# A change to a kernel

A Trainium2 kernel in raw Bass. Each change is traced through the code before it is run; then its result is given, and at the end why.

## The inputs

From the reference program:

~~~python
kernel_name = 'mk_decoder_preln_d1_seqx_r8_3d5442'
~~~

The reference program's inputs, by name, type and shape:

~~~text
x: float32 [4, 256, 256]
ctx_2048: float32 [4, 64, 256]
itok_BxS_0_1023: int32 [4, 256]
L0_attn_W: float32 [8, 256, 256]
L0_xattn_W_kvc: float32 [256, 64]
L0_xattn_W_dq: float32 [256, 96]
L0_xattn_W_uq: float32 [96, 2048]
L0_xattn_W_qr: float32 [96, 1024]
L0_xattn_W_uk: float32 [64, 2048]
L0_xattn_W_kr: float32 [64, 64]
L0_xattn_W_uv: float32 [64, 2048]
L0_xattn_W_o: float32 [2048, 256]
L0_ffn_w1: float32 [704, 256]
L0_ffn_w2: float32 [704, 256]
L0_ffn_w3: float32 [256, 704]
~~~

## The kernel

This version passes the check below. Parts that the changes do not touch are left out, as marked.

~~~python
from contextlib import ExitStack
import numpy as np
import concourse.bass as bass
from concourse import mybir
F32 = mybir.dt.float32
F16 = mybir.dt.float16
BF16 = mybir.dt.bfloat16
I32 = mybir.dt.int32
U32 = mybir.dt.uint32
ALU = mybir.AluOpType
ACT = mybir.ActivationFunctionType
AX = mybir.AxisListType
P = 128
B, S, D = 4, 256, 256
T = B * S
NT = T // P
# ... lines 17 to 19 left out
L = 8
LK = 64
H, HD, R = 16, 128, 64
QC, KVC = 96, 64
LOOKBACK = 8
F = 704
FJ = (F + P - 1) // P
# ... lines 27 to 32 left out
TOTALS = (slice(0, 2), slice(2, 4), slice(4, 6), slice(6, L))
# ... lines 34 to 37 left out
def build(nc, x, w_attn, ident16, ident32, ctxT, seg, w_kvc, w_dq, w_ukqT, w_qr, w_uvT, w_kr, w_o, w12, w3, rope_q, rope_k,
          key_index, neg_eye, out):
    with ExitStack() as ctx:
        def sb(name, shape, dt):
            return ctx.enter_context(nc.sbuf_tensor(name, shape, dt))
        def ps(name, shape, dt):
            return ctx.enter_context(nc.psum_tensor(name, shape, dt))
        def sem(name):
            return ctx.enter_context(nc.semaphore(name))
        xs = sb("xs", [P, NT, D], F32)
        arena_a = sb("arena_a", [P, L * KD * D], F32)
        arena_o = sb("arena_o", [P, H * D], F32)
        arena_u = sb("arena_u", [P, 2 * H * HD], F32)
        stack_w_f32 = arena_a[:, :].rearrange("p (l c) -> p l c", l=L)
        rotary_q = [a[:, :].rearrange("p (n m s) -> p n m s", n=2, s=S) for a in (arena_a, arena_o)]
        wo = arena_o[:, :].rearrange("p (h d) -> p h d", h=H)
        hidden_parts0 = arena_o[:, 0:FJ * 512].bitcast(F16).rearrange("p (n j t) -> p n j t", n=2, j=FJ)
        probs = [arena_u[:, n * H * LK:(n + 1) * H * LK].rearrange("p (h k) -> p h k", h=H) for n in (3, 2)]
        probs_T = [arena_u[:, n * H * LK:(n + 1) * H * LK] for n in (0, 1)]
        arena_k = sb("arena_k", [P, KD * 2 * F + FJ * D], F32)
        wkvc = sb("wkvc", [P, KD, 2 * KVC], F32)
        wdq = sb("wdq", [P, KD, QC], F32)
        wqr = sb("wqr", [QC, H * R], F32)
        wkr = sb("wkr", [KVC, 2, 2 * R], F32)
        cos_sin_q = sb("cos_sin_q", [P, 2, S], F32)
        cos_sin_k = sb("cos_sin_k", [P, 4, LK], F32)
        key_middle = sb("key_middle", [P, 1], F32)
        neg_eye_sb = sb("neg_eye_sb", [P, 8 * LK], BF16)
        masked = sb("masked", [P, T], BF16)
        id32 = sb("id32", [P, P], F32)
# ... lines 68 to 74 stand in the diff
        srec = sb("srec", [P, 2, H], F32)
        ff_sums = sb("ff_sums", [P, 4], F32)
        ff_scales = sb("ff_scales", [P, 4], F32)
        ff_upper = sb("ff_upper", [P, 4], F32)
        ff_lower = sb("ff_lower", [P, 4], F32)
        stack_w = sb("stack_w", [P, L, KD, D], F16)
        stack_below = sb("stack_below", [P, KD * D], F16)
        id16 = sb("id16", [P, P], F16)
        ones = sb("ones", [P, P], F32)
# ... lines 84 to 87 left out
        stats = sb("stats", [P, NT, 6], F32)
        row_mean_var = sb("row_mean_var", [P, NT, 2], F32)
        rstd = sb("rstd", [P, NT], F32)
# ... lines 91 to 99 left out
        peak_sum = sb("peak_sum", [P, NT], F32)
        peak_total = sb("peak_total", [P, NT], F32)
        round_factor = sb("round_factor", [P, NT], F32)
        floor_recip = sb("floor_recip", [P, NT], F32)
        product_scale = sb("product_scale", [P, NT], F32)
        above_magic = sb("above_magic", [P, NT, D], F32)
        w3_buffer = sb("w3_buffer", [P, FJ * D], F16)
        row_high = sb("row_high", [P, NT, D], F16)
        row_low = sb("row_low", [P, NT, D], F16)
        rows_T = sb("rows_T", [P, NT, 4 * P], F16)
        def part(arena, start, *dims):
            size = int(np.prod(dims))
            v = arena[:, start:start + size]
            if len(dims) == 2:
                v = v.rearrange("p (a b) -> p a b", a=dims[0])
            return v
# ... lines 116 to 126 stand in the diff
        stack_w_flat = stack_w[:, :, :, :].rearrange("p l k d -> p (l k d)")
        ff_w12_ternary = part(stack_w_flat, 0, KD, 2 * F)
        ff_w3_ternary = part(w3_buffer, 0, FJ, D)
        ff_below = above_magic[:, :, :].rearrange("p i d -> p (i d)")[:, 0:FJ * D // 2].bitcast(F16)
        segs = row_high[:, :, :].rearrange("p i d -> p (i d)").bitcast(I32)
        seg_distance = row_low[:, :, :].rearrange("p i d -> p (i d)").bitcast(F32)
        above_halves = above_magic[:, :, :].rearrange("p i d -> p (i d)").bitcast(F16).rearrange("p (i d n) -> p i d n", i=NT, n=2)
        int_rows_T = rows_T[:, :, 0:KD * P]
        wake = stack_below[:]
        gate_tanh = part(arena_u, 0, 2, 512)
        hidden = part(arena_u, 3 * H * LK, 2, 512)
        banks = [ps(f"bank{n}", [P, 512], F32) for n in range(8)]
        def bank(n):
            return banks[n][:, :]
        def tile_product(i):
            return bank(i // G % 2)[:, D * (i % G):D * (i % G) + D]
        def turn_bank(g):
            return bank(3 if g == 1 else 2)
        def turned_rows(g):
            return turn_bank(g).bitcast(F16).rearrange("p (j c) -> p j c", j=G)
# ... lines 147 to 156 left out
        mask_ready = sem("mask_ready")
        queryside_in = sem("queryside_in")
# ... lines 159 to 166 stand in the diff
        rot_in = sem("rot_in")
        krot_ready = sem("krot_ready")
# ... lines 169 to 172 left out
        queries_normed = sem("queries_normed")
# ... lines 174 to 176 left out
        latent_copied = sem("latent_copied")
# ... lines 178 to 181 left out
        scores_shifted = sem("scores_shifted")
# ... lines 183 to 188 left out
        attn_added = sem("attn_added")
        ff_thresholds_ready = sem("ff_thresholds_ready")
# ... lines 191 to 193 left out
        ff_totals_ready = sem("ff_totals_ready")
# ... lines 195 to 210 left out
        stack_thresholds_ready = sem("stack_thresholds_ready")
# ... lines 212 to 228 left out
        half = lambda h: slice(LK * (h % 2), LK * (h % 2) + LK)
# ... lines 230 to 232 left out
        hidden_parts = [hidden_parts0, arena_a[:, 0:FJ * 512].bitcast(F16).rearrange("p (n j t) -> p n j t", n=2, j=FJ)]
        SCALE = 1.0 / float(np.sqrt(np.float32(HD + R)))
# ... lines 235 to 241 stand in the diff
        KEY_STEPS = FIRST_VALUES + VALUES
        TOTALS_BANK = (4, 5, 4, 4)
# ... lines 244 to 249 stand in the diff
            return bank((4 if n == FIRST_KEYS + 1 else 6) + e)
# ... lines 251 to 269 stand in the diff
            def load_x(g):
                sp.dma_start(xs[:, G * g:G * g + G, :], x.rearrange("(i p) d -> p i d", p=P)[:, G * g:G * g + G, :]).then_inc(x_in[g], 16)
# ... lines 272 to 286 left out
            sp.dma_start(uvT, w_uvT).then_inc(uv_in, 16)
            for n in range(2):
                sp.dma_start(wo[:, H // 2 * n:H // 2 * (n + 1), :], w_o[:, H // 2 * n:H // 2 * (n + 1), :]).then_inc(w_o_in, 16)
# ... lines 290 to 294 left out
            sp.wait_ge(key_step_done, FIRST_VALUES)
            sp.dma_start(ff_w12, w12).then_inc(ff_in, 16)
            sp.dma_start(ff_w3[:, 0:FJ - 1, :], w3[:, 0:FJ - 1, :]).then_inc(ff_in, 16)
            sp.dma_start(ff_w3[0:F - (FJ - 1) * P, FJ - 1, :], w3[0:F - (FJ - 1) * P, FJ - 1, :]).then_inc(ff_in, 16)
            for i in range(NT):
                sp.wait_ge(rows_ready, i + 1)
                sp.dma_start(out[P * i:P * (i + 1), :], xs[:, i, :]).then_inc(rows_out, 16)
            sp.wait_ge(rows_out, 16 * NT)
        @block.scalar
        def _(act):
# ... lines 305 to 313 left out
            def deviations(n):
                act.wait_ge(var_ready, n + 1)
                nc.scalar.activation(row_std[:, NORMS[n]], row_var[:, NORMS[n]], ACT.Ln).then_inc(log_ready, 1)
                act.wait_ge(log_ready, n + 1)
                nc.scalar.activation(rstd[:, NORMS[n]], row_std[:, NORMS[n]], ACT.Exp, scale=-0.5).then_inc(root_ready, 1)
            def key_copy(n):
                act.wait_ge(key_step_done, n + 1)
                n = key_work(n)
                if n < FIRST_KEYS:
                    last = nc.scalar.copy(key_factors[:, 4 * n:4 * n + 4, :], bank(6 + n)[:, 0:4 * QC].rearrange("p (m c) -> p m c", m=4))
                elif n < FIRST_VALUE_FACTORS:
                    for e in range(2):
                        h = 4 * (n - FIRST_KEYS) + e
                        last = nc.scalar.copy(absorbed_keys[:, :, h:h + 3:2, :].rearrange("q b m k -> q m b k"),
                                              absorbed_bank(n, e)[0:QC, :].rearrange("q (m b k) -> q m b k", m=2, b=B))
                elif n < FIRST_VALUES:
# ... lines 330 to 347 stand in the diff
            def round_rows(h, s):
                q, g = s // 2, 2 * h + s % 2
# ... lines 350 to 354 left out
            def high_halves(g):
                act.wait_ge(dequantised[g], 1)
                for i in range(G * g, G * g + G):
                    last = nc.scalar.copy(row_high[:, i, :], above_magic[:, i, :])
                last.then_inc(high_ready[g], 1)
            def copy_halves(g):
                act.wait_ge(turned[g], HALVED + 1)
                nc.scalar.copy(rows_T[:, G * g:G * g + G, :].bitcast(U32), turned_rows(g).bitcast(U32)).then_inc(turned_copied[g], 1)
# ... lines 363 to 370 left out
            def copy_query_rows(b):
                act.wait_ge(queriesT_done, b + 1)
                nc.scalar.copy(query_rows_T(b).rearrange("p k (i t) -> p i k t", i=2),
                               rows_bank(b).rearrange("p (i k t) -> p i k t", i=2, k=KD)).then_inc(queriesT_copied, 1)
            def copy_latent(b):
                act.wait_ge(latent_done, b + 1)
                nc.scalar.copy(latent_qT[:, S * b:S * (b + 1)], latent_bank(b)[0:QC, 0:S]).then_inc(latent_copied, 1)
            def exps(i):
                act.wait_ge(scores_shifted, 2 * i + 2)
                nc.scalar.activation(probs[i % 2], probs[i % 2], ACT.Exp, scale=SCALE).then_inc(exp_done, 1)
            def copy_probs(i, n):
                act.wait_ge(probsT_done, 2 * i + n + 1)
                nc.scalar.copy(probs_T[i % 2][:, 512 * n:512 * n + 512], probs_bank(i, n)).then_inc(probsT_copied, 1)
            def high_rows(tiles):
                for i in tiles:
                    act.wait_ge(ff_normed, i + 1)
                    nc.scalar.copy(row_high[:, i, :], normed[:, i, :]).then_inc(ff_high_ready, 1)
# ... lines 388 to 409 left out
            def hidden_high(n):
# ... lines 411 to 413 left out
                nc.scalar.copy(hidden_parts[c][r, 0, j, :], hidden[r, n % 2, :]).then_inc(hidden_high_done, 1)
# ... lines 415 to 440 left out
            key_copy(5)
            copy_halves(0)
            high_halves(1)
            key_copy(6)
            copy_halves(1)
            round_rows(0, 8)
            key_copy(7)
            sum_layer(6)
            round_rows(0, 9)
            key_copy(8)
            sum_layer(7)
            for s in range(10, HALF):
                round_rows(0, s)
                key_copy(s - 1)
# ... lines 455 to 494 stand in the diff
            round_rows(1, 9)
            copy_probs(0, 0)
# ... lines 497 to 559 left out
            for n in range(FJ, NC * FJ):
# ... lines 561 to 563 left out
        def _(pool):
            nc.gpsimd.memset(wake, 1.0)
# ... lines 566 to 572 stand in the diff
                pool.wait_ge(factor_ready[g], q + 1)
                if q == HALVED:
                    pool.wait_ge(floor_ready[g], q)
                    scaled = peak_floor[:, q, t]
                else:
                    nc.gpsimd.tensor_tensor(floor_product[:, t], peak_floor[:, q, t], round_factor[:, t], ALU.mult).then_inc(product_ready[g], 1)
                    pool.wait_ge(product_ready[g], q + 1 - (q > HALVED))
                    scaled = floor_product[:, t]
                nc.gpsimd.tensor_tensor(peak_floor[:, q + 1, t], scaled, stack_inverse[:, q:q + 1].to_broadcast([P, G]),
                                        ALU.mult).then_inc(floor_ready[g], 1)
            def rotate_keys(n):
                if n == 0:
                    pool.wait_ge(keyside_in, 64)
                    pool.wait_ge(latent_kv_copied, 2)
                if n < 4:
                    src, dst = ((0, 0), (1, 1), (1, 2), (0, 3))[n]
                    nc.gpsimd.tensor_tensor(rot_products[:, dst, :].rearrange("p (b k) -> p b k", b=B),
                                            raw_rot_keys[:, src, :].rearrange("p (b k) -> p b k", b=B),
                                            cos_sin_k[:, dst:dst + 1, :].to_broadcast([P, B, LK]), ALU.mult).then_inc(rot_in, 1)
# ... lines 592 to 594 left out
                nc.gpsimd.tensor_tensor(key_turns[:, :, n, :],
                                        rot_products[:, 2 * n, :].rearrange("p (b k) -> p b k", b=B),
                                        rot_products[:, 2 * n + 1, :].rearrange("p (b k) -> p b k", b=B), ALU.add).then_inc(krot_ready, 1)
            def normalize(i):
# ... lines 599 to 609 stand in the diff
                next_floor(1, s)
            normalize(0)
# ... lines 612 to 616 left out
            for i in range(2, NT):
                normalize(i)
        @block.vector
        def _(dve):
            done = [0]
            def link(ins):
                done[0] += 1
                ins.then_inc(step_done, 1)
                dve.wait_ge(step_done, done[0])
            def thresholds(n):
# ... lines 627 to 631 left out
                nc.vector.tensor_scalar(stack_lower[:, t], stack_scales[:, t], -0.5, None, ALU.mult).then_inc(stack_thresholds_ready, 1)
                dve.wait_ge(stack_thresholds_ready, n + 1)
# ... lines 634 to 643 left out
            def statistics(tiles):
                for i in tiles:
                    last = nc.vector.bn_stats(stats[:, i, :], xs[:, i, :])
                link(last)
            def variances(n):
                for i in range(NT)[NORMS[n]]:
                    last = nc.vector.bn_aggr(row_mean_var[:, i, :], stats[:, i, :])
                link(last)
                nc.vector.tensor_scalar(row_var[:, NORMS[n]], row_mean_var[:, NORMS[n], 1], LN_EPS, None, ALU.add).then_inc(var_ready, 1)
            def norm_scales(n, times):
                t = NORMS[n]
                dve.wait_ge(root_ready, n + 1)
                dve.wait_ge(var_ready, n + 1)
                link(nc.vector.tensor_tensor(row_std[:, t], rstd[:, t], rstd[:, t], ALU.mult))
                link(nc.vector.tensor_tensor(row_std[:, t], row_std[:, t], row_var[:, t], ALU.mult))
                link(nc.vector.tensor_scalar(row_std[:, t], row_std[:, t], -0.5 * times, 1.5 * times, ALU.mult, ALU.add))
                link(nc.vector.tensor_tensor(rstd[:, t], rstd[:, t], row_std[:, t], ALU.mult))
# ... lines 661 to 682 left out
            def normalized(n, ready):
                for i in range(NT)[NORMS[n]]:
                    nc.vector.tensor_scalar(normed[:, i, :], xs[:, i, :], row_mean_var[:, i, 0:1], rstd[:, i:i + 1],
                                            ALU.subtract, ALU.mult).then_inc(ready, 1)
            def peaks(h, s):
# ... lines 688 to 692 left out
                nc.vector.tensor_reduce(peak[:, t], src, axis=AX.X, op=ALU.max, apply_absolute_value=True).then_inc(peaked[g], 1)
            def factors(h, s):
# ... lines 695 to 699 left out
                if q < L - 1:
                    nc.vector.scalar_tensor_tensor(peak_sum[:, t], peak[:, t], 1.0 / 127.0, peak_floor[:, q, t], ALU.mult,
                                                   ALU.add).then_inc(sum_ready[g], 1)
                else:
                    nc.vector.scalar_tensor_tensor(peak_total[:, t], peak_floor[:, q, t], 127.0, peak[:, t], ALU.mult,
                                                   ALU.add).then_inc(totals_ready[g], 1)
                    dve.wait_ge(totals_ready[g], 1)
                    nc.vector.tensor_scalar(peak_sum[:, t], peak_total[:, t], 1.0 / 127.0, None, ALU.mult).then_inc(sum_ready[g], 1)
# ... lines 708 to 739 left out
            def turn(k):
                b, n = divmod(k, 4)
                dve.wait_ge(rotary_done, k + 1)
                for c in range(2):
                    last = nc.vector.tensor_tensor(rotary_q[b % 2][:, c, 2 * n:2 * n + 2, :],
                                                   rotary_bank(k).rearrange("p (m s) -> p m s", m=2),
                                                   cos_sin_q[:, c:c + 1, :].to_broadcast([P, 2, S]), ALU.mult)
                last.then_inc(rotary_turned, 1)
            def maxima(i, m):
                if m == 0:
                    dve.wait_ge(scores_done, i + 1)
                nc.vector.tensor_reduce(smax[:, i % 2, 8 * m:8 * m + 8], bank(3 + m).rearrange("p (h k) -> p h k", k=LK), axis=AX.X,
# ... lines 752 to 755 left out
            def less_max(i):
                dve.wait_ge(max_ready, 2 * i + 2)
                if i >= 2:
                    dve.wait_ge(probsT_done, 2 * i - 2)
# ... lines 760 to 766 stand in the diff
                dve.wait_ge(exp_done, i + 1)
                link(nc.vector.tensor_reduce(ssum[:, i % 2, :], probs[i % 2], axis=AX.X, op=ALU.add))
# ... lines 769 to 779 stand in the diff
                dve.wait_ge(ff_thresholds_ready, 1)
            def low_rows(tiles):
# ... lines 782 to 784 left out
            def ternary(n):
                if n < 2 * KD:
                    k, m = divmod(n, 2)
                    w, o, th = ff_w12[:, k, F * m:F * m + F], ff_w12_ternary[:, k, F * m:F * m + F], m
                    tmp = ff_below[:, 0:F]
                elif n == 2 * KD:
                    w, o, th = ff_w3[:, 0:FJ - 1, :], ff_w3_ternary[:, 0:FJ - 1, :], 2
                    tmp = ff_below[:, 0:(FJ - 1) * D].rearrange("p (j d) -> p j d", j=FJ - 1)
                else:
                    r = slice(0, rows(FJ - 1))
                    w, o, th = ff_w3[r, FJ - 1, :], ff_w3_ternary[r, FJ - 1, :], 2
# ... lines 796 to 800 left out
            def gated(n):
# ... lines 802 to 805 left out
                nc.vector.scalar_tensor_tensor(hidden[r, n % 2, :], gate_tanh[r, n % 2, :], 1.0, gate_bank(n, 1)[r],
                                               ALU.add, ALU.mult).then_inc(hidden_done, 1)
# ... lines 808 to 813 left out
            def add_results(j):
                if j < 3:
                    dve.wait_ge(result_done, 2 * j + 2)
                for i in (2 * j, 2 * j + 1):
                    if j == 3:
                        dve.wait_ge(result_done, i + 1)
                    nc.vector.scalar_tensor_tensor(xs[:, i, :], result(i), 0.5 / ROW_SCALE, xs[:, i, :], ALU.mult, ALU.add).then_inc(rows_ready, 1)
# ... lines 821 to 867 left out
            for s in range(9, HALF):
# ... lines 869 to 877 left out
                if s == 13:
                    dve.wait_ge(x_in[3], 16)
                    statistics((6, 7))
                elif s == 14:
                    variances(1)
                elif s == 15:
                    norm_scales(1, 1.0)
# ... lines 885 to 888 left out
            statistics((0, 1))
            variances(2)
            add_stack(1)
            norm_scales(2, 1.0)
# ... lines 893 to 905 stand in the diff
            factors(1, 2)
            turn(1)
            turn(2)
# ... lines 909 to 916 stand in the diff
            factors(1, 6)
            dequantise(2)
# ... lines 919 to 980 left out
            dve.wait_ge(attn_added, 4)
# ... lines 982 to 997 left out
            dve.wait_ge(attn_added, 6)
# ... lines 999 to 1013 left out
            dve.wait_ge(attn_added, NT)
# ... lines 1015 to 1040 left out
        def _(pe):
            def weight_totals(n):
                t = TOTALS[n]
                pe.wait_ge(stack_sums_ready, t.stop)
                if n == 2:
                    pe.wait_ge(key_step_copied, FIRST_KEYS + 2)
                elif n == 3:
                    pe.wait_ge(stack_thresholds_ready, 3)
                nc.tensor.matmul(bank(TOTALS_BANK[n])[:, t], ones[:], stack_sums[:, t], start=True, stop=True).then_inc(stack_totals_ready, 1)
# ... lines 1050 to 1076 left out
            def multiply(h, s):
                q, g = s // 2, 2 * h + s % 2
                pe.wait_ge(turned_copied[g], q + 1)
                if h == 0:
                    pe.wait_ge(stack_ternary_ready, q + 1)
                elif q == 0:
                    pe.wait_ge(stack_added, g - 1)
                parts = 2 if q == HALVED else 1
                for i in range(G * g, G * g + G):
                    for n in range(parts * KD):
                        last = nc.tensor.matmul(tile_product(i), rows_T[:, i, n * P:(n + 1) * P], stack_w[:, q, n // parts, :], start=n == 0,
                                                stop=n == parts * KD - 1)
                last.then_inc(products_ready[g], 1)
            def key_step(n, part):
# ... lines 1091 to 1100 stand in the diff
                            h = 2 * (4 * n + m) + e
                            last = nc.tensor.matmul(bank(6 + n)[half(e), QC * m:QC * (m + 1)], ukqT[:, h, 0:KVC], ukqT[:, h, KVC:],
                                                    start=True, stop=True)
                elif n < FIRST_VALUE_FACTORS:
                    if part == 0:
                        pe.wait_ge(key_step_copied, (2, 2, 3, 5)[n - FIRST_KEYS])
                        if n == FIRST_KEYS + 1:
                            pe.wait_ge(stack_thresholds_ready, 2)
                    m = part
                    for e in range(2):
                        last = nc.tensor.matmul(absorbed_bank(n, e)[0:QC, B * LK * m:B * LK * (m + 1)],
                                                key_factors[half(e), 2 * (n - FIRST_KEYS) + m, :], kvc[half(e), :], start=True, stop=True)
                elif n < FIRST_VALUES:
                    j = n - FIRST_VALUE_FACTORS
                    m = part
                    if part == 0:
                        pe.wait_ge(key_step_copied, (4, 7, 7, 8)[j])
                        if j == 0:
                            pe.wait_ge(uv_in, 16)
                            pe.wait_ge(w_o_in, 32)
                    for e in range(2):
# ... lines 1122 to 1143 stand in the diff
                        o = (i % 2 * KD + k) * P
                        last = nc.tensor.transpose(rows_bank(b)[:, o:o + P], normed[:, i, k * P:(k + 1) * P], id32[:])
                last.then_inc(queriesT_done, 1)
            def latent_queries(b):
                pe.wait_ge(queriesT_copied, b + 1)
                if b == 2:
                    pe.wait_ge(latent_copied, b)
                for k in range(KD):
                    last = nc.tensor.matmul(latent_bank(b)[0:QC, 0:S], wdq[:, k, :], query_rows_T(b)[:, k, :], start=k == 0, stop=k == KD - 1)
                last.then_inc(latent_done, 1)
            def rotary(k):
                b, n = divmod(k, 4)
# ... lines 1156 to 1161 stand in the diff
                                            latent_qT[:, S * b:S * (b + 1)], start=True, stop=True)
                last.then_inc(rotary_done, 1)
            def nope_scores(i, m):
                tok = slice(P * i, P * (i + 1))
                if i == 0:
# ... lines 1167 to 1172 stand in the diff
                if i == 0:
                    pe.wait_ge(mask_ready, 1)
                for m in range(2):
                    nc.tensor.matmul(bank(3 + m), masked[half(m), P * i:P * (i + 1)], neg_eye_sb[half(m), :], start=False, stop=False)
# ... lines 1177 to 1180 left out
            def rope_scores(i, part):
                b = i // 2
                pos = slice(P * (i % 2), P * (i % 2 + 1))
# ... lines 1184 to 1187 left out
                for r in range(4 * part, 4 * part + 4):
                    for n in range(2):
                        for m in range(2):
                            last = nc.tensor.matmul(bank(3 + m)[:, LK * r:LK * (r + 1)], rotary_q[b % 2][half(m), n, r, pos],
                                                    key_turns[half(m), b, n, :], start=False, stop=n == 1 and r == H // 2 - 1)
# ... lines 1193 to 1196 left out
                rope_scores(i, 0)
                rope_scores(i, 1)
# ... lines 1199 to 1206 stand in the diff
                    pe.wait_ge(probsT_copied, 2 * i + 1)
                for m in range(4):
                    last = nc.tensor.transpose(probs_bank(i, part)[:, m * P:(m + 1) * P],
                                               probs[i % 2][:, 8 * part + 2 * m:8 * part + 2 * m + 2, :].rearrange("p h k -> p (h k)"), id32[:])
# ... lines 1211 to 1224 stand in the diff
                        for k in range(KD):
                            o = (n * KD + k) * P
                            last = nc.tensor.transpose(norms_bank(j)[:, i % 2, o:o + P], half_of[:, i, k * P:(k + 1) * P], id16[:])
                last.then_inc(ffT_done, 1)
            def gate_products(n, parts=(0, 1)):
                c, j = divmod(n, FJ)
# ... lines 1231 to 1237 stand in the diff
                for m in parts:
                    for k in range(2 * KD):
                        last = nc.tensor.matmul(gate_bank(n, m)[0:rows(j)],
                                                ff_w12_ternary[:, k // 2, F * m + P * j:F * m + P * j + rows(j)],
# ... lines 1242 to 1245 left out
            def results(i):
                c = i // (NT // NC)
                if i == 0:
                    pe.wait_ge(ff_ternary_ready, 6)
                    pe.wait_ge(attn_added, NT)
                t = slice(P * (i % (NT // NC)), P * (i % (NT // NC) + 1))
                for j in range(FJ):
                    r = slice(0, rows(j))
                    if i % (NT // NC) == 0:
                        pe.wait_ge(hidden_low_done, FJ * c + j + 1)
# ... lines 1256 to 1273 left out
            pe.wait_ge(latent_kv_copied, 1)
# ... lines 1275 to 1278 left out
            for s in range(1, 6):
                turn_stack(0, s)
                if s in (2, 5):
                    multiply(0, s)
                    whole_key_step(s)
                else:
                    key_step(s, 0)
                    multiply(0, s)
                    key_step(s, 1)
                if s == 1:
                    weight_totals(1)
            whole_key_step(6)
            turn_stack(0, 6)
            weight_totals(2)
            multiply(0, 6)
            turn_stack(0, 7)
            key_step(7, 0)
            multiply(0, 7)
# ... lines 1297 to 1303 stand in the diff
                    key_step(s, 0)
                    multiply(0, s)
                    key_step(s, 1)
# ... lines 1307 to 1347 stand in the diff
            rotary(5)
            multiply(1, 7)
# ... lines 1350 to 1352 left out
            multiply(1, 8)
# ... lines 1354 to 1357 left out
            multiply(1, 9)
# ... lines 1359 to 1381 left out
            multiply(1, 15)
# ... lines 1383 to 1388 left out
            turn_rows(2)
            turn_rows(3)
            latent_queries(2)
            latent_queries(3)
            rotary(8)
            rotary(9)
            turn_probs(3, 0)
# ... lines 1396 to 1402 stand in the diff
            rotary(12)
            values(3, 1)
# ... lines 1405 to 1446 left out
            for i in range(3, NT):
                results(i)
def kernel(**inputs):
    import concourse.bacc as bacc
    import ml_dtypes
    from concourse.bass_utils import run_bass_kernel_spmd
    nc = bacc.Bacc("TRN2", target_bir_lowering=False, num_devices=1)
# ... lines 1454 to 1459 stand in the diff
    w3 = np.concatenate([w3, np.zeros((FJ * P - F, D), np.float32)]).reshape(FJ, P, D)
    freq = (1.0 / 10000.0 ** (np.arange(R // 2, dtype=np.float32) / (R // 2))).astype(np.float32)
    angle = np.arange(S, dtype=np.float32)[None, :] * freq[:, None]
    cos, sin = np.cos(angle), np.sin(angle)
    ck, sk = cos[:, :LK], sin[:, :LK]
    arrays = {
        "x": even_odd(a["x"]).reshape(T, D),
        "w_attn": even_odd(a["L0_attn_W"].transpose(0, 2, 1)).reshape(L, P, KD, D).transpose(1, 0, 2, 3).reshape(P, L, KD * D),
        "ident16": np.eye(P, dtype=np.float16),
        "ident32": np.eye(P, dtype=np.float32),
        "ctxT": a["ctx_2048"].reshape(B * LK, KD, P).transpose(2, 1, 0),
        "seg": a["itok_BxS_0_1023"].astype(np.int32).reshape(T),
        "w_kvc": np.tile(a["L0_xattn_W_kvc"].reshape(KD, P, KVC).transpose(1, 0, 2), (1, 1, 2)),
# ... lines 1473 to 1481 stand in the diff
        "rope_k": np.stack([np.tile(np.concatenate([u, v]), (2, 1)) for u, v in ((ck, ck), (-sk, sk), (ck, -ck), (sk, sk))],
                           axis=1),
        "key_index": -np.tile(np.arange(LK, dtype=np.float32), 2)[:, None] - LOOKBACK / 2,
        "neg_eye": np.tile(NEG * np.eye(LK), (2, 8)).astype(ml_dtypes.bfloat16),
# ... lines 1486 to 1491 left out
    return r.results[0]["out"].reshape(B, S, KD, D // KD).swapaxes(2, 3).reshape(B, S, D)
~~~

## The check

Each version is built for the chip and then run in the instruction-level simulator with its race detector on. The run must end, and the outputs must be finite and agree with the reference within bounds. A version can fail by a data race, a semaphore race, a deadlock, NaN or inf, wrong values, a read of memory that it has not written, or a refusal by the build. The simulator fills memory that was never written with NaN and refuses most reads of bytes that still belong to an earlier tile.

## Change 1, to the kernel above

~~~diff
--- before.py
+++ after.py
@@ -68,7 +68,7 @@
         kvc = sb("kvc", [P, B * LK], F32)
         key_turns = sb("key_turns", [P, B, 2, LK], F32)
         absorbed_keys = sb("absorbed_keys", [QC, B, H, LK], F32)
-        absorbed_values = sb("absorbed_values", [P, B, H // 2, D], F32)
+        absorbed_values = sb("absorbed_values", [P, B // 2, 2, H // 2, D], F32)
         latent_qT = sb("latent_qT", [QC, T], F32)
         smax = sb("smax", [P, 2, H], F32)
         ssum = sb("ssum", [P, 2, H], F32)
@@ -116,11 +116,11 @@
         ukqT = part(arena_k, 0, H, KVC + QC)
         uvT = part(arena_k, H * (KVC + QC), H, KVC)
         ctx_T = part(arena_k, H * (2 * KVC + QC), KD, B * LK)
-        absorbed_values_flat = absorbed_values[:, :, :, :].rearrange("p b m d -> p (b m d)")
+        absorbed_values_flat = absorbed_values[:, :, :, :, :].rearrange("p c e m d -> p (c e m d)")
         rot_products = part(absorbed_values_flat, (B * H // 2 - 4) * D, 4, B * LK)
         raw_rot_keys = part(absorbed_values_flat, (B * H // 2 - 6) * D, 2, B * LK)
         value_factors = part(arena_u, 0, H // 2, D)
-        latent_blocks = part(arena_u, H // 2 * D, B, 2 * LK)
+        swapped_latents = part(arena_u, H // 2 * D, B * LK)
         key_factors = part(arena_u, H // 2 * D + B * 2 * LK, H // 2, QC)
         ff_w12 = part(arena_k, 0, KD, 2 * F)
         ff_w3 = part(arena_k, KD * 2 * F, FJ, D)
@@ -159,8 +159,7 @@
         latent_kv_done = sem("latent_kv_done")
         array_awake = sem("array_awake")
         latent_kv_copied = sem("latent_kv_copied")
-        blocks_zero = sem("blocks_zero")
-        blocks_ready = sem("blocks_ready")
+        latents_swapped = sem("latents_swapped")
         key_step_done = sem("key_step_done")
         key_step_copied = sem("key_step_copied")
         dist_ready = sem("dist_ready")
@@ -235,7 +234,7 @@
         CH = 512
         NC = T // CH
         rows = lambda j: min(P, F - j * P)
-        KEY_FACTORS, KEYS, VALUE_FACTORS, VALUES = 2, H // 4, H // 4, B * H // 4
+        KEY_FACTORS, KEYS, VALUE_FACTORS, VALUES = 2, H // 4, H // 4, B * H // 8
         FIRST_KEYS = KEY_FACTORS
         FIRST_VALUE_FACTORS = FIRST_KEYS + KEYS
         FIRST_VALUES = FIRST_VALUE_FACTORS + VALUE_FACTORS
@@ -244,6 +243,10 @@
         LAST_KEYS = FIRST_VALUE_FACTORS - 1
         def key_work(n):
             return {LAST_KEYS: LAST_KEYS + 1, LAST_KEYS + 1: LAST_KEYS}.get(n, n)
+        def value_bank(n, e):
+            return bank((4 if n % 2 else 6) + e)
+        def attn_bank(i, e):
+            return bank(7 if e == 0 else (4, 5, 5, 1, 1, 1, 1, 1)[i])
         def key_bank(n):
             return bank(5 if n == FIRST_VALUE_FACTORS else 6 + n % 2)
         def absorbed_bank(n, e):
@@ -251,19 +254,19 @@
         def rows_bank(b):
             return bank((3, 5, 0, 1)[b])
         def latent_bank(b):
-            return bank((5, 5, 2, 0)[b])
+            return bank((1, 5, 2, 0)[b])
         def rotary_bank(k):
             return bank(3 + k % 2 if k < 4 else 5 if k < 8 or k % 2 == 0 else 2)
         def gate_bank(n, m):
-            return bank(((0, 1), (2, 5), (6, 7))[n % 3 if n < FJ else n % 2][m])
+            return bank(((0, 5), (2, 4), (1, 7))[n % 3 if n < FJ else n % 2][m])
         def probs_bank(i, part):
             return bank({(2, 1): 2, (NT - 1, 1): 3}.get((i, part), 6))
         def norms_bank(j):
-            return bank((0, 1, 3, 4)[j]).bitcast(F16).rearrange("p (i c) -> p i c", i=2)
+            return bank((0, 2, 3, 6)[j]).bitcast(F16).rearrange("p (i c) -> p i c", i=2)
         def result(i):
             if i >= NT - 2:
                 return bank((7, 0)[i - NT + 2])[:, 0:D]
-            return bank((3, 4, 6)[i // 2])[:, i % 2 * D:i % 2 * D + D]
+            return bank((3, 6, 1)[i // 2])[:, i % 2 * D:i % 2 * D + D]
         block = ctx.enter_context(nc.Block())
         @block.sync
         def _(sp):
@@ -330,18 +333,15 @@
                     j = n - FIRST_VALUE_FACTORS
                     last = nc.scalar.copy(value_factors[:, 2 * j:2 * j + 2, :], key_bank(n).rearrange("p (m d) -> p m d", m=2))
                 else:
-                    b, j = divmod(n - FIRST_VALUES, H // 4)
-                    if b == B - 1 and j == 0:
+                    c, j = divmod(n - FIRST_VALUES, H // 4)
+                    if c == 1 and j == 0:
                         act.wait_ge(krot_ready, 2)
-                    last = nc.scalar.copy(absorbed_values[:, b, 2 * j:2 * j + 2, :], key_bank(n).rearrange("p (m d) -> p m d", m=2))
+                    for e in range(2):
+                        last = nc.scalar.copy(absorbed_values[:, c, e, 2 * j:2 * j + 2, :], value_bank(n, e).rearrange("p (m d) -> p m d", m=2))
                 last.then_inc(key_step_copied, 1)
             def latent_keys():
                 act.wait_ge(latent_kv_done, 1)
                 nc.scalar.copy(kvc[:], bank(6)[:, 0:B * LK]).then_inc(latent_kv_copied, 1)
-                act.wait_ge(blocks_zero, 1)
-                for e in range(2):
-                    last = nc.scalar.copy(latent_blocks[half(e), :, half(e)], bank(6)[half(e), 0:B * LK].rearrange("p (b k) -> p b k", b=B))
-                last.then_inc(blocks_ready, 1)
             def rotary_keys():
                 act.wait_ge(latent_kv_done, 2)
                 nc.scalar.copy(raw_rot_keys.rearrange("p n c -> p (n c)"), bank(7)).then_inc(latent_kv_copied, 1)
@@ -455,40 +455,32 @@
                 if s == 14:
                     deviations(1)
             key_copy(15)
+            deviations(2)
             key_copy(16)
-            deviations(2)
+            copy_query_rows(0)
             key_copy(17)
-            key_copy(18)
-            copy_query_rows(0)
             round_rows(1, 0)
-            deviations(3)
             copy_latent(0)
             copy_turned(0)
-            key_copy(19)
             round_rows(1, 1)
-            key_copy(20)
             copy_turned(1)
-            copy_query_rows(1)
             round_rows(1, 2)
-            copy_latent(1)
             copy_turned(2)
             round_rows(1, 3)
-            key_copy(21)
+            deviations(3)
             copy_turned(3)
             round_rows(1, 4)
-            key_copy(22)
             round_rows(1, 5)
             copy_turned(4)
+            copy_query_rows(1)
             round_rows(1, 6)
             copy_turned(5)
+            copy_latent(1)
             high_halves(2)
-            key_copy(23)
             copy_turned(6)
             round_rows(1, 7)
-            key_copy(24)
             high_halves(3)
             exps(0)
-            key_copy(25)
             copy_turned(7)
             round_rows(1, 8)
             copy_turned(8)
@@ -566,7 +558,6 @@
             nc.gpsimd.memset(ones[:], 1.0).then_inc(ones_set, 1)
             nc.gpsimd.memset(peak_floor[:, 0, :], Q_EPS / 127.0).then_inc(floors_set, 1)
             nc.gpsimd.memset(ff_sums[:], 0.0).then_inc(ff_sums_zero, 1)
-            nc.gpsimd.memset(latent_blocks, 0.0).then_inc(blocks_zero, 1)
             def next_floor(h, s):
                 q, g = s // 2, 2 * h + s % 2
                 t = slice(G * g, G * g + G)
@@ -599,11 +590,20 @@
                 pool.wait_ge(recip_done, i + 1)
                 nc.gpsimd.tensor_tensor(probs[i % 2], probs[i % 2], srec[:, i % 2, :].unsqueeze(2).to_broadcast([P, H, LK]),
                                         ALU.mult).then_inc(probs_done, 1)
+            def swap_latents():
+                pool.wait_ge(latent_kv_copied, 1)
+                swapped = swapped_latents.rearrange("p (c e k) -> p c e k", c=B // 2, e=2)
+                latents = kvc[:].rearrange("p (c e k) -> p c e k", c=B // 2, e=2)
+                for e in range(2):
+                    last = nc.gpsimd.tensor_copy(swapped[:, :, e, :], latents[:, :, 1 - e, :])
+                last.then_inc(latents_swapped, 1)
             pool.wait_ge(stack_thresholds_ready, 1)
             for s in range(HALF):
                 if s in (4, 8, 12):
                     pool.wait_ge(stack_thresholds_ready, s // 4 + 1)
                 next_floor(0, s)
+                if s == 7:
+                    swap_latents()
                 if s in (2, 3, 4, 5, 8, 9):
                     rotate_keys((2, 3, 4, 5, 8, 9).index(s))
             for s in range(9):
@@ -760,7 +760,8 @@
                 if i == 1:
                     dve.wait_ge(key_step_done, KEY_STEPS)
                 for m in range(2):
-                    nc.vector.tensor_tensor(probs[i % 2][:, 8 * m:8 * m + 8, :], bank(3 + m).rearrange("p (h k) -> p h k", k=LK),
+                    place = (m + i // 2) % 2
+                    nc.vector.tensor_tensor(probs[i % 2][:, place:H:2, :], bank(3 + m).rearrange("p (h k) -> p h k", k=LK),
                                             smax[:, i % 2, 8 * m:8 * m + 8].unsqueeze(2).to_broadcast([P, 8, LK]),
                                             ALU.subtract).then_inc(scores_shifted, 1)
             def sums(i):
@@ -769,11 +770,12 @@
                 nc.vector.reciprocal(srec[:, i % 2, :], ssum[:, i % 2, :]).then_inc(recip_done, 1)
             def add_attn(i):
                 dve.wait_ge(attn_done, i + 1)
-                nc.vector.tensor_tensor(xs[:, i, :], bank(7)[:, 0:D], xs[:, i, :], ALU.add).then_inc(attn_added, 1)
+                link(nc.vector.tensor_tensor(xs[:, i, :], attn_bank(i, 0)[:, 0:D], xs[:, i, :], ALU.add))
+                nc.vector.tensor_tensor(xs[:, i, :], attn_bank(i, 1)[:, 0:D], xs[:, i, :], ALU.add).then_inc(attn_added, 1)
             def feed_forward_thresholds():
                 dve.wait_ge(ff_totals_ready, 1)
-                link(nc.vector.tensor_scalar(ff_scales[:, 0:2], bank(1)[:, 0:2], 1.0 / (F * D), 1e-8, ALU.mult, ALU.add))
-                link(nc.vector.tensor_reduce(ff_sums[:, 0:1], bank(1)[:, 2:4], axis=AX.X, op=ALU.add))
+                link(nc.vector.tensor_scalar(ff_scales[:, 0:2], bank(0)[:, 0:2], 1.0 / (F * D), 1e-8, ALU.mult, ALU.add))
+                link(nc.vector.tensor_reduce(ff_sums[:, 0:1], bank(0)[:, 2:4], axis=AX.X, op=ALU.add))
                 link(nc.vector.tensor_scalar(ff_scales[:, 2:3], ff_sums[:, 0:1], 1.0 / (F * D), 1e-8, ALU.mult, ALU.add))
                 nc.vector.tensor_scalar(ff_upper[:, 0:3], ff_scales[:, 0:3], 0.5, None, ALU.mult)
                 nc.vector.tensor_scalar(ff_lower[:, 0:3], ff_scales[:, 0:3], -0.5, None, ALU.mult).then_inc(ff_thresholds_ready, 1)
@@ -893,13 +895,9 @@
             normalized(2, queries_normed)
             peaks(1, 0)
             factors(1, 0)
-            statistics((2, 3))
-            variances(3)
             first_rows(3)
             peaks(1, 1)
             factors(1, 1)
-            norm_scales(3, 1.0)
-            normalized(3, queries_normed)
             dve.wait_ge(queryside_in, 80)
             turn(0)
             peaks(1, 2)
@@ -909,8 +907,12 @@
             peaks(1, 3)
             factors(1, 3)
             turn(3)
+            statistics((2, 3))
+            variances(3)
             peaks(1, 4)
             factors(1, 4)
+            norm_scales(3, 1.0)
+            normalized(3, queries_normed)
             peaks(1, 5)
             factors(1, 5)
             peaks(1, 6)
@@ -1091,10 +1093,7 @@
                 n = key_work(n)
                 if n < FIRST_KEYS:
                     if part == 0:
-                        if n == 0:
-                            pe.wait_ge(blocks_ready, 1)
-                        else:
-                            pe.wait_ge(latent_kv_copied, 2)
+                        pe.wait_ge(latent_kv_copied, n + 1)
                         pe.wait_ge(ukq_in, 16)
                     for m in (2 * part, 2 * part + 1):
                         for e in range(2):
@@ -1122,22 +1121,26 @@
                         h = 2 * (2 * j + m) + e
                         last = nc.tensor.matmul(key_bank(n)[half(e), D * m:D * (m + 1)], uvT[:, h, :], wo[:, h, :], start=True, stop=True)
                 else:
-                    b, j = divmod(n - FIRST_VALUES, H // 4)
+                    c, j = divmod(n - FIRST_VALUES, H // 4)
                     m = part
                     if part == 0:
-                        pe.wait_ge(key_step_copied, n - 1)
                         if n == FIRST_VALUES:
-                            pe.wait_ge(blocks_ready, 1)
-                    last = nc.tensor.matmul(key_bank(n)[:, D * m:D * (m + 1)], latent_blocks[:, b, :], value_factors[:, 2 * j + m, :],
-                                            start=True, stop=True)
+                            pe.wait_ge(latents_swapped, 1)
+                            pe.wait_ge(key_step_copied, FIRST_VALUES)
+                        elif n == FIRST_VALUES + 1:
+                            pe.wait_ge(stack_thresholds_ready, len(TOTALS))
+                        else:
+                            pe.wait_ge(key_step_copied, n - 1)
+                    pair = slice(2 * LK * c, 2 * LK * (c + 1))
+                    for e, latents in enumerate((kvc[:], swapped_latents)):
+                        last = nc.tensor.matmul(value_bank(n, e)[:, D * m:D * (m + 1)], latents[half(e), pair], value_factors[half(e), 2 * j + m, :],
+                                                start=True, stop=True)
                 if part == 1:
                     last.then_inc(key_step_done, 1)
             def whole_key_step(n):
                 key_step(n, 0)
                 key_step(n, 1)
             def turn_rows(b):
-                if b == 1:
-                    pe.wait_ge(latent_copied, 1)
                 for i in (2 * b, 2 * b + 1):
                     pe.wait_ge(queries_normed, i + 1)
                     for k in range(KD):
@@ -1156,6 +1159,8 @@
                 pe.wait_ge(latent_copied, b + 1)
                 if k >= 2:
                     pe.wait_ge(rotary_turned, k if 4 <= k < 9 else k - 1)
+                if k == 8:
+                    pe.wait_ge(attn_added, 3)
                 for e in range(2):
                     m = 2 * n + e
                     last = nc.tensor.matmul(rotary_bank(k)[:, S * e:S * (e + 1)], wqr[:, 2 * R * m:2 * R * (m + 1)],
@@ -1167,6 +1172,8 @@
                     pe.wait_ge(rotary_turned, 4)
                 else:
                     pe.wait_ge(scores_shifted, 2 * i - 1 + m)
+                if i == 2 and m == 1:
+                    pe.wait_ge(attn_added, 1)
                 nc.tensor.matmul(bank(3 + m), latent_qT[:, tok], absorbed_keys[:, i // 2, 8 * m:8 * m + 8, :].rearrange("q h k -> q (h k)"),
                                  start=True, stop=False)
             def mask_scores(i):
@@ -1199,8 +1206,6 @@
             def turn_probs(i, part):
                 if part == 0:
                     pe.wait_ge(probs_done, i + 1)
-                    if i == 0:
-                        pe.wait_ge(key_step_copied, KEY_STEPS)
                 if part == 0 and i > 0:
                     pe.wait_ge(probsT_copied, 2 * i)
                 elif part == 1 and i not in (2, NT - 1):
@@ -1211,14 +1216,21 @@
                 last.then_inc(probsT_done, 1)
             def values(i, part):
                 pe.wait_ge(probsT_copied, 2 * i + part + 1)
-                if part == 0 and i >= 1:
-                    pe.wait_ge(attn_added, i)
+                if part == 0:
+                    if i == 0:
+                        pe.wait_ge(scores_shifted, 4)
+                    else:
+                        pe.wait_ge(attn_added, i)
+                b = i // 2
                 for m in range(4 * part, 4 * part + 4):
-                    last = nc.tensor.matmul(bank(7)[:, 0:D], probs_T[i % 2][:, P * m:P * (m + 1)], absorbed_values[:, i // 2, m, :],
-                                            start=m == 0, stop=m == H // 2 - 1)
+                    for n in range(2):
+                        last = nc.tensor.matmul(attn_bank(i, n)[:, 0:D], probs_T[i % 2][half(n), P * m:P * (m + 1)],
+                                                absorbed_values[half(n), b // 2, (n + b) % 2, m, :], start=m == 0, stop=m == H // 2 - 1)
                 if part == 1:
                     last.then_inc(attn_done, 1)
             def turn_norms(j):
+                if j == 0:
+                    pe.wait_ge(ff_thresholds_ready, 1)
                 for i in (2 * j, 2 * j + 1):
                     pe.wait_ge(ff_low_ready, i + 1)
                     for n, half_of in enumerate((row_high, row_low)):
@@ -1231,7 +1243,9 @@
                 if n == 0:
                     pe.wait_ge(ff_ternary_ready, 2 * KD)
                 pe.wait_ge(ffT_copied, NT // 4 * (c + 1))
-                if n == 2:
+                if n == 1:
+                    pe.wait_ge(scores_shifted, 2 * NT)
+                elif n == 2:
                     pe.wait_ge(attn_added, NT)
                 elif n >= 3:
                     pe.wait_ge(hidden_done, n - 2 if n < FJ + 2 else n - 1)
@@ -1297,7 +1311,7 @@
             key_step(7, 1)
             for s in range(8, HALF):
                 turn_stack(0, s)
-                if s < 10:
+                if s < 12:
                     multiply(0, s)
                     whole_key_step(s)
                 else:
@@ -1307,41 +1321,36 @@
                 if s == 9:
                     weight_totals(3)
             pe.wait_ge(queryside_in, 80)
-            for n in range(16, 19):
-                whole_key_step(n)
+            whole_key_step(16)
+            key_step(17, 0)
             turn_rows(0)
-            whole_key_step(19)
+            key_step(17, 1)
             latent_queries(0)
             turn_stack(1, 0)
             rotary(0)
             multiply(1, 0)
+            pe.wait_ge(key_step_copied, KEY_STEPS)
             rotary(1)
-            whole_key_step(20)
             turn_stack(1, 1)
-            turn_rows(1)
             rotary(2)
             multiply(1, 1)
-            latent_queries(1)
             rotary(3)
             turn_stack(1, 2)
-            whole_key_step(21)
             multiply(1, 2)
             turn_stack(1, 3)
-            whole_key_step(22)
             multiply(1, 3)
             latent_scores(0)
             turn_stack(1, 4)
             rope_scores(0, 0)
             multiply(1, 4)
             rope_scores(0, 1)
+            turn_rows(1)
             turn_stack(1, 5)
+            latent_queries(1)
+            multiply(1, 5)
             rotary(4)
-            multiply(1, 5)
-            whole_key_step(23)
             turn_stack(1, 6)
-            whole_key_step(24)
             multiply(1, 6)
-            whole_key_step(25)
             latent_scores(1)
             turn_stack(1, 7)
             rope_scores(1, 0)
@@ -1396,7 +1405,8 @@
             rotary(10)
             turn_probs(3, 1)
             pe.wait_ge(ff_sums_ready, 3)
-            nc.tensor.matmul(bank(1)[:, 0:4], ones[:], ff_sums[:], start=True, stop=True).then_inc(ff_totals_ready, 1)
+            pe.wait_ge(latent_copied, 4)
+            nc.tensor.matmul(bank(0)[:, 0:4], ones[:], ff_sums[:], start=True, stop=True).then_inc(ff_totals_ready, 1)
             values(3, 0)
             rotary(11)
             scores(4)
@@ -1454,6 +1464,7 @@
     a = {k: np.asarray(v) for k, v in inputs.items()}
     def even_odd(v):
         return v.reshape(*v.shape[:-1], D // KD, KD).swapaxes(-1, -2).reshape(v.shape)
+    paired = [m + H // 2 * e for m in range(H // 2) for e in range(2)]
     kr = a["L0_xattn_W_kr"]
     kr_swapped = np.concatenate([kr[:, R // 2:], kr[:, :R // 2]], axis=1)
     w3 = even_odd(a["L0_ffn_w3"].T)
@@ -1473,9 +1484,9 @@
         "w_dq": a["L0_xattn_W_dq"].reshape(P, KD, QC),
         "w_ukqT": np.concatenate([a[f"L0_xattn_W_{n}"].reshape(c, H, HD).transpose(2, 1, 0) for n, c in (("uk", KVC), ("uq", QC))], axis=2),
         "w_qr": a["L0_xattn_W_qr"].reshape(QC, 2, H // 2, R).swapaxes(1, 2).reshape(QC, H * R),
-        "w_uvT": a["L0_xattn_W_uv"].reshape(KVC, H, HD).transpose(2, 1, 0),
+        "w_uvT": a["L0_xattn_W_uv"].reshape(KVC, H, HD)[:, paired].transpose(2, 1, 0),
         "w_kr": np.stack([np.concatenate([kr, kr], axis=1), np.concatenate([kr_swapped, kr_swapped], axis=1)], axis=1),
-        "w_o": even_odd(a["L0_xattn_W_o"]).reshape(H, HD, D).transpose(1, 0, 2),
+        "w_o": even_odd(a["L0_xattn_W_o"]).reshape(H, HD, D)[paired].transpose(1, 0, 2),
         "w12": np.concatenate([a["L0_ffn_w1"], a["L0_ffn_w2"]]).T.reshape(P, KD, 2 * F),
         "w3": w3.transpose(1, 0, 2),
         "rope_q": np.stack([np.tile(cos, (4, 1)), np.tile(sin, (4, 1))], axis=1),
~~~

### Trace

1. Diff, in order:
   - `absorbed_values` becomes [P,2,2,8,256].
   - `latent_blocks` becomes `swapped_latents`.
   - `blocks_zero`/`blocks_ready` become `latents_swapped`.
   - VALUES goes from 16 to 8.
   - New `value_bank` and `attn_bank`; `latent_bank`, `gate_bank`, `norms_bank` and `result` get new banks.
   - ACT copies each value step as two banks; its calls are reordered.
   - Pool loses a memset and gains `swap_latents`.
   - DVE: interleaved `place`, two-add `add_attn`, totals in bank 0, later norms(3).
   - PE: new value steps, split `values`, moved and new waits.
   - Host: `paired` order of `w_uvT` and `w_o`.

2. Sizes. `absorbed_values` is 2·2·8·256 = 8192 floats, as 4·8·256 was. In `arena_u` (4096 floats), `value_factors` is 0–2047, `swapped_latents` 2048–2303 and `key_factors` 2560–3327. Nothing grows. The flat blocks of `raw_rot_keys` and `rot_products` are 26–31, which is c=1, e=1, m=2..7. They are overwritten first by step 15 (c=1, j=1). `krot_ready` 2 is awaited at c=1, j=0, so that reuse is ordered.

3. Step numbers: FIRST_VALUES = 2+4+4 = 10 and KEY_STEPS = 18, so value steps are 10–17. Even steps write banks 6/7, odd steps 4/5. PE calls steps 10–15 in the loop, then 16, then 17 in two parts. ACT calls `key_copy(s-1)` for 9–14, then 15, 16, 17. No step is missing.

4. Head layout. `paired[2m+e] = m+8e`. The factor step uses h = 2(2j+m)+e on half(e), so half 0 holds heads 0–7 and half 1 holds 8–15. Both `w_uvT` and `w_o` get the same permutation.

5. Is the batch right? Step c, e=0 multiplies `kvc` half 0, so output half n is batch 2c+n. With e=1 it uses swapped columns, so output half n is batch 2c+1−n, heads 8–15. `values` reads `[half(n), b//2, (n+b)%2]`. For b=3: n=0 reads e=1, batch 2+1−0 = 3; n=1 reads e=0, batch 2+1 = 3. For b=0: n=0 reads e=0, batch 0; n=1 reads e=1, batch 0. `place = (m + i//2) % 2` puts head group m in transposed half (m+b)%2, which matches. `smax` stays in head order, while sums and reciprocals follow the new slots together.

6. Who writes the swapped latents first? Pool waits `latent_kv_copied` 1, copies `kvc` within the same partitions, and increments `latents_swapped`. Step 10 waits for 1. Every byte is written, so the removed memset is not missed. Operands are SBUF, legal for Pool. The later reuse as `probs[1]` waits `key_step_done` KEY_STEPS = 18.

7. First key steps. Step 0 writes bank 6 and waits `latent_kv_copied` 1, after the only remaining read of bank 6. Step 1 writes bank 7 and waits 2. Both are covered.

8. Value bank reuse. Step 10 waits copied 10, so banks 5, 6 and 7 are free. Step 11 writes bank 4, which held totals 3, and waits `stack_thresholds_ready` 4. Step 12 waits copied 11, step 17 waits copied 16: always the step two earlier. Could step 11 deadlock? With s<12, `multiply(0, 11)` is issued first, so DVE can reach peaks of s=13. Peaks of s=14 need `multiply(0,12)`, which needs the layer-6 ternary and so thresholds(3). Thresholds(3) therefore precedes anything held back by step 11.

9. Matmul legality. The operands `latents[half(e), pair]` and `value_factors[half(e), ...]` share partitions, with 64 rows, 128 outputs and 256 columns. The Trainium skill's tiling text in its PSUM page warns that different row tiles must not access one bank together. Here e=0 and e=1 go to different banks, and `values` likewise sends n=0 to bank 7 and n=1 elsewhere. Each bank has a single open accumulation group, so no start clears another's bits.

10. Latent 0 in bank 1. DVE issues `add_stack(1)` before `normalized(2, ...)`, and `turn_rows(0)` waits on that, so products of g=1 have been consumed. Before `multiply(1,1)` rewrites bank 1, `rotary(0)` has waited `latent_copied` 1. `rotary(1)` writes bank 4 after `key_step_copied` 18; this wait also covers bank 5 for `turn_rows(1)` and banks 6 and 7 for the removed `turn_probs` wait.

11. Moved norm 3. ACT runs `round_rows(1,3)`, then `deviations(3)`. DVE supplies variances after `turn(3)`, which needs PE `rotary(3)`, whose inputs were copied earlier. DVE `norm_scales(3)` comes after `factors(1,4)`, which needs `multiply(1,2)`: available. `copy_query_rows(1)` then meets `turn_rows(1)`. `multiply(1,5)` needs `copy_turned(5)` after `round_rows(1,6)`, whose peaks need only `multiply(1,4)`. `copy_latent(1)` follows, then `rotary(4)`. No cycle.

12. Attention banks. values(0) uses bank 4 after `scores_shifted` 4, that is after scores 0 and 1 were read; scores(2), m=1, waits `attn_added` 1. values(1) and (2) use bank 5; `rotary(8)` waits `attn_added` 3. Is `turn(7)` done with bank 5 before values(1)? The PE calls between are left out; scores(2) needs all of rotary batch 1, and the printed lines show no inversion. values(3..7) use bank 1 after `latent_queries(3)` consumed `rows_bank(3)`, serialized by `attn_added`.

13. `add_attn`: each instruction has one PSUM input and one SBUF input. The first is linked, so the same-engine read of `xs` is ordered; only the second increments `attn_added`.

14. Feed-forward. Totals go to bank 0 after `latent_copied` 4; `turn_norms(0)` waits `ff_thresholds_ready`. Gate 1's bank 4 waits `scores_shifted` 16; gate 2's banks 1/7 wait `attn_added` 8. Gate 0's bank 5 and norms 1's bank 2 succeed rotary reads, whose call order is in left-out lines. Results in banks 3 and 6 follow norms copied before; results in bank 1 follow gates of chunk 0, consumed before chunk 1's hidden values.

15. Forecast: the arithmetic mapping closes exactly and each printed bank handover has a wait. The riskiest access is `values(0)` writing score bank 4, closed by `pe.wait_ge(scores_shifted, 4)` and the scores-side `attn_added` 1. Residual risk is the bank-5 and bank-2 order in unprinted lines. A pass is the expectation.

Verdict before the run: it passes the check (chance of passing: 75 in 100).

### Result

The version passed the check. It also gave the right result on a Trainium2 chip.

## Why change 1 passed

A near version failed with a data race:

~~~text
RaceCondition: Serialization hazard (Pool instruction with Q7 core 4 reading SBUF partitions 64-79 then Pool instruction with Q7 core 0 reading SBUF partitions 64-79): the earlier instruction is Pool instruction #27 and engine Pool is only synchronized with Pool instructions through #24 when the current instruction issues; two Q7 cores both reading, or both writing, the same 16 SBUF partitions at the same time can corrupt data and hang the Pool engine (seen on trn2 hardware). Make the Pool engine wait for the earlier instruction's completion before it issues the current one.
Earlier instruction:
[cut]
~~~

From that version to this one:

~~~diff
--- before.py
+++ after.py
@@ -472,9 +472,9 @@
             round_rows(1, 4)
             round_rows(1, 5)
+            copy_turned(4)
             copy_query_rows(1)
-            copy_turned(4)
             round_rows(1, 6)
+            copy_turned(5)
             copy_latent(1)
-            copy_turned(5)
             high_halves(2)
             copy_turned(6)
@@ -596,5 +596,5 @@
                 latents = kvc[:].rearrange("p (c e k) -> p c e k", c=B // 2, e=2)
                 for e in range(2):
-                    last = nc.gpsimd.tensor_copy(swapped[half(1), :, e, :], latents[half(1), :, 1 - e, :])
+                    last = nc.gpsimd.tensor_copy(swapped[:, :, e, :], latents[:, :, 1 - e, :])
                 last.then_inc(latents_swapped, 1)
             pool.wait_ge(stack_thresholds_ready, 1)
~~~

The place that could most easily have broken is the new Pool copy in `swap_latents`. This version writes `nc.gpsimd.tensor_copy(swapped[:, :, e, :], latents[:, :, 1 - e, :])`, whose operands start at partition 0, so Q7 core k serves partitions 16k to 16k+15, as in the neighbouring full-height Pool instructions.

The near version used `swapped[half(1), ...]`, with `half(1)` = partitions 64–127. Cores are counted from the operand's start partition (settled fact), so core 0 then took 64–79, the block that core 4 takes in a full-height instruction. The message reports exactly this: core 4, then core 0, both reading partitions 64–79, with Pool synchronized only through #24 while the earlier instruction is #27. The rule, from the message, is that two Q7 cores must not both read, or both write, the same 16 partitions unless Pool waits for the earlier instruction. The GPSIMD page adds that consecutive Pool instructions are no barrier between cores.

The message does not name the instructions' code. The later one reads from partition 64 with core 0, which among the printed Pool instructions only the half-height copy does; the earlier one is a full-height instruction, likely a last multiply of `next_floor`, for whose completion the printed code does not make Pool wait before the copy. Full height removes the overlap without a wait. Half 0 of the swapped block is now written too but never read: the e=1 product takes `latents[half(e), pair]` only at half 1, so copying it is harmless.

The trace in hindsight. The forecast was right, but the deciding risk was not tested. Step 6 comes nearest: "within the same partitions" and "legal for Pool" are true, yet it never asks which Q7 core serves which partitions against neighbouring Pool instructions. Step 9's "Each bank has a single open accumulation group" is true: the value steps put two groups (m = 0, 1) in a bank, but each is one matmul with `start=True, stop=True`, so the first is closed before the second starts. Its "no start clears another's bits" is too broad: the second start clears the bits of the closed first group, which is harmless because nothing more is added there. Step 12's words that `latent_queries(3)` consumed `rows_bank(3)` are loose: ACT's `copy_query_rows(3)` reads that bank, and `latent_queries(3)` waits for that copy. Steps 12 and 14 rested on left-out lines (bank 5, bank 2); the pass settles those doubts for the simulator, and the chip run gave the right result.

To carry over. When a change adds a Pool compute instruction, check that its operands' start partition gives each 16-partition block to the same Q7 core as in the unsynchronized Pool instructions around it.
